# A change to a kernel

A Trainium2 kernel in raw Bass for eight cores. Each change is traced through the code before it is run; then its result is given, and at the end why.

## The inputs

From the reference program:

~~~python
kernel_name = 'mk_prb_d1_jaxref_1024_69aaa1'
~~~

The reference program's inputs, by name, type and shape, before any split over the cores:

~~~text
L0_attn_inputs: float32 [8, 8192, 1024]
L0_attn_ln1_g: float32 [1024]
L0_attn_ln1_b: float32 [1024]
L0_attn_ln2_g: float32 [1024]
L0_attn_ln2_b: float32 [1024]
L0_attn_tm_mix_k: float32 [1024]
L0_attn_tm_mix_v: float32 [1024]
L0_attn_tm_mix_r: float32 [1024]
L0_attn_tm_Wk: float32 [1024, 1024]
L0_attn_tm_Wv: float32 [1024, 1024]
L0_attn_tm_Wr: float32 [1024, 1024]
L0_attn_time_decay: float32 [1024]
L0_attn_time_first: float32 [1024]
L0_attn_Wo: float32 [1024, 1024]
L0_attn_cm_mix_k: float32 [1024]
L0_attn_cm_mix_r: float32 [1024]
L0_attn_cm_Wk: float32 [1024, 4096]
L0_attn_cm_Wv: float32 [4096, 1024]
L0_attn_cm_Wr: float32 [1024, 1024]
L0_ffn_W1: float32 [4096, 1024]
L0_ffn_b1: float32 [4096]
L0_ffn_W2: float32 [1024, 4096]
L0_ffn_b2: float32 [1024]
~~~

## The kernel

This version passes the check below. Parts that the changes do not touch are left out, as marked.

~~~python
import numpy as np
from collections import defaultdict
from contextlib import ExitStack
import concourse.bass as bass
import concourse.mybir as mybir
from concourse.bass_utils import run_bass_kernel_spmd
F32 = mybir.dt.float32
BF16 = mybir.dt.bfloat16
I8 = mybir.dt.int8
AF = mybir.ActivationFunctionType
ALU = mybir.AluOpType
AX = mybir.AxisListType.X
E = 1024
FF = 4096
EC = E // 128
FC = FF // 128
NT = 512
T_TOTAL = 8192
N_CORES = 8
LN0_EPS = 1e-5
LN_EPS = 1e-3
ENGS = ("tensor", "vector", "scalar", "sync", "gpsimd")
LAG = 4
NB_RING = 7
NB_EARLY = 4
BLOCK_NS = 1740.0
SUM_NS = 4200.0
WRITE_NS = 5200.0
LATE = 5
class Streams:
    OWN = {"tensor": "T", "vector": "V", "scalar": "S"}
    def __init__(self):
        self.ops = {k: [] for k in ENGS}
        self.count = defaultdict(int)
        self.seen = {k: defaultdict(int) for k in ENGS}
    def put(self, eng, fn, waits=(), sem="own", by=1):
        ws = []
        for tok in waits:
# ... lines 39 to 44 left out
        if sem == "own":
            sem = self.OWN.get(eng)
        if sem is not None:
            self.count[sem] += by
        self.ops[eng].append((ws, fn, sem, by))
        return (sem, self.count[sem]) if sem is not None else None
class Lanes:
    def __init__(self):
        self.pos = 0.0
        self.budget = 0.0
        self.lanes = []
        self.paced = None
    def start(self, prio, gen):
        lane = [prio, gen, 0.0]
        self.lanes.append(lane)
        self.lanes.sort(key=lambda x: x[0])
        return lane
    def step(self, lane):
        try:
            got = next(lane[1])
        except StopIteration:
            self.lanes.remove(lane)
            return None
        return got
    def pump(self):
        while self.budget > 0:
# ... lines 71 to 79 left out
            else:
                self.budget -= got
    def drain(self, lane, until=lambda: False):
        while lane in self.lanes and not until():
            ahead = next((x for x in self.lanes if x is not lane and x[0] < lane[0]), None)
            got = self.step(ahead if ahead is not None else lane)
            if got is not None and got > 0:
                self.budget -= got
        self.budget = max(self.budget, -3000.0)
    def pace(self, gen, every):
        self.paced = [gen, every, self.pos]
    def pace_out(self):
        if self.paced is not None:
            for _ in self.paced[0]:
                pass
            self.paced = None
    def advance(self, ns, used=0.0):
        self.pos += ns
        while self.paced is not None and self.paced[2] <= self.pos:
            self.paced[2] += self.paced[1]
            if next(self.paced[0], None) is None:
                self.paced = None
        self.budget += ns * 0.93 - used
        self.pump()
def build_program(t_total=T_TOTAL):
    n_tiles = t_total // NT
    nc = bass.Bass("TRN2", target_bir_lowering=False, dynamic_dma_scratch_size=4096)
    xS = nc.dram_tensor("xS", [n_tiles, 128, EC * NT], F32, kind="ExternalInput").ap()
    outS = nc.dram_tensor("outS", [n_tiles, 128, EC * NT], F32, kind="ExternalOutput").ap()
    xnS = nc.dram_tensor("xnS", [n_tiles, 128, EC * NT], BF16, kind="Internal").ap()
    resS = nc.dram_tensor("resS", [n_tiles, 128, EC * NT], F32, kind="Internal").ap()
    ROWS = {"wkvr": 8, "wo": 4, "cwr": 8, "cwk": 16, "cwv": 16, "w1t": 16, "w2t": 16}
    COLS = {"wkvr": 3072, "wo": 2048, "cwr": 1024, "cwk": 2048, "cwv": 2048,
            "w1t": 2048, "w2t": 2048}
    wdram, zdram = {}, {}
    for w in ROWS:
        wdram[w] = nc.dram_tensor(w, [ROWS[w] * 128, COLS[w]], F32, kind="ExternalInput").ap()
        zdram[w] = nc.dram_tensor("z" + w, [ROWS[w] * 128, COLS[w]], BF16, kind="Internal").ap()
    VEC = {"g1": EC, "b1v": EC, "g2": EC, "b2v": EC, "mk": EC, "mv": EC,
# ... lines 119 to 121 left out
    vdram = nc.dram_tensor("vecs", [128, n_vec], F32, kind="ExternalInput").ap()
    ctx = ExitStack()
    enter = ctx.enter_context
    def S(name, shape, dt=F32):
        return enter(nc.sbuf_tensor(name, shape, dt))
    vecs = S("vecs_s", [128, n_vec])
    cv, at = {}, 0
# ... lines 129 to 150 left out
    xk2 = S("xk2", [128, EC * NT], BF16)
    xr2 = S("xr2", [128, EC * NT], BF16)
    att = S("att", [128, EC * NT], BF16)
    big = S("big", [128, FC * NT], BF16)
    W4 = S("W4", [128, 4, NT + 1])
    SS = S("SS", [128, 2, NT])
    ND = S("ND", [128, 2, NT])
    ER = S("ER", [128, NT])
    GG = S("GG", [128, LATE * NT], BF16)
    TT = S("TT", [128, 3, 2 * NT])
    sq = TT.bitcast(BF16)
    hp = [S(f"hp{i}", [128, 2, NT + 1], BF16) for i in range(2)]
    MM = S("MM", [128, NT])
    R0 = S("R0", [128, NT])
    R01 = S("R01", [128, NT])
    R2 = S("R2", [128, NT])
    RC = [S(f"RC{i}", [128, NT]) for i in range(2)]
    RO = [S(f"RO{i}", [128, NT]) for i in range(3)]
    XC = [S(f"XC{i}", [128, NT]) for i in range(2)]
# ... lines 170 to 175 left out
    pb = [enter(nc.psum_tensor(f"pb{i}", [128, NT], F32)) for i in range(8)]
# ... lines 177 to 182 left out
    sems = {nm: enter(nc.semaphore("sem_" + nm)) for nm in semnames}
    st = Streams()
    ln = Lanes()
    def DVE(fn, *waits):
        return st.put("vector", fn, waits)
    def ACT(fn, *waits):
        return st.put("scalar", fn, waits)
    def PE(fn, waits=(), inc=True):
        return st.put("tensor", fn, waits, sem="own" if inc else None)
    def dma(eng, sem, out, in_, *waits):
        return st.put(eng, lambda e: e.dma_start(out=out, in_=in_), waits, sem=sem, by=16)
    def ck(t, c):
        return t[:, c * NT:(c + 1) * NT]
    def pair(t, p):
        return t[:, p * 2 * NT:(p + 1) * 2 * NT].rearrange("q (c n) -> q c n", c=2)
    def twice(t):
        return t[:].unsqueeze(1).broadcast_to([128, 2, NT])
    tk = {}
    bank_free = [[] for _ in range(8)]
    tk["const"] = dma("scalar", "CONST", vecs[:], vdram)
    x_in = {0: [dma("sync", f"XP{p}", x[:, p * 1024:(p + 1) * 1024], xS[0][:, p * 1024:(p + 1) * 1024])
                for p in range(4)]}
    for t, val in [(ones_bf, 1.0), (ones_f, 1.0), (hlast, 0.0), (h2last, 0.0), (carry, 0.0)] + \
            [(t, v) for v, t in cst.items()]:
        z = DVE(lambda v, t=t, val=val: v.memset(t[:], val))
    tk["init"] = DVE(lambda v: v.memset(carry[:, :, 0:1], -1.0e38), z)
    a = ACT(lambda s: s.activation(out=wdec[:], in_=cv["td"], func=AF.Exp), tk["const"], tk["init"])
    tk["wd0"] = DVE(lambda v: v.tensor_scalar_mul(out=wdec[:], in0=wdec[:], scalar1=-1.0), a)
    a = DVE(lambda v: v.tensor_add(cuw[:], wdec[:], cv["tf"]), tk["wd0"], tk["const"])
    tk["cuw"] = ACT(lambda s: s.activation(out=cuw[:], in_=cuw[:], func=AF.Exp), a)
    class Ring:
        def __init__(self, name, slots):
            self.name, self.slots, self.n, self.at = name, slots, len(slots), 0
            self.held = 0
            self.free = [[] for _ in slots]
    rA, rB, rC = Ring("A", ringA), Ring("B", ringB), Ring("C", ringC)
    rB.n = NB_EARLY
    RING = {"wkvr": rA, "cwr": rC}
    zready = {}
    prepared = {}
    plan = {"A": [("wkvr", g) for g in range(8)],
            "B": [("wo", r) for r in range(4)] + [("cwk", r) for r in range(16)]
            + [("cwv", r) for r in range(2 * (EC - LATE))],
            "C": [("cwr", c) for c in [*range(EC - LATE, EC), *range(EC - LATE)]]}
    def prepare(ring):
        w, row = plan[ring.name].pop(0)
        i = ring.at % ring.n
        ring.at += 1
        ring.held += 1
        slot = ring.slots[i]
        rows = slice(row * 128, (row + 1) * 128)
        ready = dma("gpsimd", f"G{ring.name}{i}", slot[:], wdram[w][rows, :], *ring.free[i])
        back = dma("sync", f"W{ring.name}{i}", zdram[w][rows, :], slot[:], ready)
        zready[(w, row)] = [back]
        prepared[(w, row)] = (slot, ready, ring, i, back)
    def refill(*rings):
        for ring in rings:
            while plan[ring.name] and ring.held < ring.n:
                prepare(ring)
    ahead = {}
    def fetch(w, row):
        if (w, row) in prepared:
            return prepared.pop((w, row))
        if (w, row) in ahead:
            return ahead.pop((w, row))
        ring = RING.get(w, rB)
        assert ring.held < ring.n
        i = ring.at % ring.n
        ring.at += 1
        ring.held += 1
        slot = ring.slots[i]
        rows = slice(row * 128, (row + 1) * 128)
        sem = f"{ring.name}{i}"
        assert len(zready[(w, row)]) == (2 if w in ("w1t", "w2t") else 1)
        ready = dma("sync", sem, slot[:], zdram[w][rows, :], *ring.free[i], *zready[(w, row)])
        return slot, ready, ring, i, None
    def prefetch(w, row):
        ahead[(w, row)] = fetch(w, row)
    def release(unit, tok):
        ring, i, back = unit[2:]
        ring.free[i] = [tok, back]
        ring.held -= 1
        refill(ring)
    def block(bank, slot, col, rhs, start, stop, *waits):
        w = list(waits)
        if start:
            w += bank_free[bank]
        tok = None
        for k in range(8):
            tok = PE(lambda t, k=k: t.matmul(pb[bank][:], slot[:, col + k * 128:col + (k + 1) * 128],
                                             rhs[k], start=start and k == 0, stop=stop and k == 7),
                     w if k == 0 else (), inc=k == 7)
        return tok
    short = {"banks": [2, 3, 4, 5, 6, 7], "at": 0}
    def short_bank():
        bk = short["banks"][short["at"] % len(short["banks"])]
        short["at"] += 1
        return bk
    xn_st = {}
    big_free = [[] for _ in range(4)]
    def ln0_stats(j):
        a0, b0 = TT[:, 0, :], TT[:, 1, :]
        t1 = DVE(lambda v: v.tensor_add(a0, x[:, 0:1024], x[:, 1024:2048]), *x_in[j][:2],
                 tk.get("sq_free"))
        yield 1220.0
        t2 = DVE(lambda v: v.tensor_add(b0, x[:, 2048:3072], x[:, 3072:4096]), *x_in[j][2:])
        yield 1220.0
        t3 = DVE(lambda v: v.tensor_add(a0, a0, b0), t1, t2)
        yield 1300.0
        t4 = DVE(lambda v: v.tensor_add(TT[:, 0, 0:NT], TT[:, 0, 0:NT], TT[:, 0, NT:2 * NT]), t3)
        yield 750.0
        yield -2500.0
        bk = short_bank()
        t5 = PE(lambda t: t.matmul(pb[bk][:], ones_f[:], TT[:, 0, 0:NT], start=True, stop=True),
                [t4, *bank_free[bk]])
        ln.pos += 900.0
        m0 = ACT(lambda s: s.activation(out=MM[:], in_=pb[bk][:], func=AF.Copy, scale=1.0 / E),
                 t5, tk.get("d_done"), tk.get("ln2_done"))
        bank_free[bk] = [m0]
        yield -2500.0
        d = []
        for p in range(4):
            d.append(DVE(lambda v, p=p: v.tensor_sub(pair(x, p), pair(x, p), twice(MM)), m0))
            yield 1220.0
        tk["d_done"] = d[-1]
        s = None
        for p in range(4):
            s = ACT(lambda s_, p=p: s_.activation(out=sq[:].rearrange("q a n -> q (a n)")[:, p * 1024:(p + 1) * 1024],
                                                  in_=x[:, p * 1024:(p + 1) * 1024], func=AF.Square), d[p], t5)
        yield -4500.0
        bk2 = short_bank()
        sqv = sq[:].rearrange("q a n -> q (a n)")
        for c in range(EC):
            t6 = PE(lambda t, c=c: t.matmul(pb[bk2][:], ones_bf[:], ck(sqv, c), start=c == 0, stop=c == EC - 1),
                    [s, *bank_free[bk2]] if c == 0 else (), inc=c == EC - 1)
        ln.pos += BLOCK_NS
        tk["sq_free"] = t6
        a1 = ACT(lambda s_: s_.activation(out=R0[:], in_=pb[bk2][:], func=AF.Ln, scale=1.0 / E, bias=LN0_EPS),
                 t6, tk.get("ln0_done"), tk.get("norm_done"))
        a2 = ACT(lambda s_: s_.activation(out=R01[:], in_=pb[bk2][:], func=AF.Ln, scale=(1.0 + LN_EPS) / E,
                                          bias=LN0_EPS * LN_EPS))
        bank_free[bk2] = [a2]
        ACT(lambda s_: s_.activation(out=R0[:], in_=R0[:], func=AF.Exp, scale=-0.5), a1)
        tk[f"rstd{j}"] = ACT(lambda s_: s_.activation(out=R01[:], in_=R01[:], func=AF.Exp, scale=-0.5), a2)
    hp_free = [None, None]
    tt_free = [None, None]
    hp_at = {"n": 0}
    def shift_mix(src_tok, p, gname, bname, last, src):
        i = hp_at["n"] % 2
        hp_at["n"] += 1
        h = hp[i]
        a0 = ACT(lambda s: s.copy(out=h[:, :, 0:1], in_=last[:, 2 * p:2 * p + 2].unsqueeze(2)),
                 hp_free[i], tk["init"], tk["const"])
        for c in range(2):
            a1 = ACT(lambda s, c=c: s.activation(out=h[:, c, 1:NT + 1], in_=src[:, c, :], func=AF.Identity,
                                                 scale=cv[gname][:, 2 * p + c:2 * p + c + 1],
                                                 bias=cv[bname][:, 2 * p + c:2 * p + c + 1]), src_tok)
        a2 = ACT(lambda s: s.copy(out=last[:, 2 * p:2 * p + 2].unsqueeze(2), in_=h[:, :, NT:NT + 1]), a0, a1)
        return h, i, a2
    def mix(h, i, ready, p, outs, first):
        tc = TT[:, 2, :].rearrange("q (c n) -> q c n", c=2)
        t = DVE(lambda v: v.tensor_sub(tc, h[:, :, 1:NT + 1], h[:, :, 0:NT]), ready,
                tk.get("mixed"))
        yield 1300.0
        for mname, dst in outs:
            for c in range(2):
                m = DVE(lambda v, c=c, mname=mname, dst=dst: v.scalar_tensor_tensor(
                    out=ck(dst, 2 * p + c), in0=tc[:, c, :], scalar=cv[mname][:, 2 * p + c:2 * p + c + 1],
                    in1=h[:, c, 0:NT], op0=ALU.mult, op1=ALU.add), t, *first)
                yield 760.0
        hp_free[i] = m
        tk["mixed"] = m
    mixer = {"hold": False, "busy": False}
    def ln0_mix(j):
        pend = None
        kvr_free = [tk.get("kvr_done")]
        outs = [("mk", xk), ("mv", xv), ("mr", xr)]
        for p in range(4):
            if mixer["hold"]:
                if pend is not None:
                    yield from mix(*pend, outs, kvr_free)
                    pend = None
                mixer["busy"] = False
                while mixer["hold"]:
                    yield -2000.0
            mixer["busy"] = True
            ta = TT[:, p % 2, :].rearrange("q (c n) -> q c n", c=2)
            ts = DVE(lambda v, p=p, ta=ta: v.tensor_mul(ta, pair(x, p), twice(R01)),
                     tk[f"rstd{j}"], tt_free[p % 2], tk.get("sq_free"))
            nxt = (*shift_mix(ts, p, "g1", "b1v", hlast, ta), p)
            tt_free[p % 2] = nxt[2]
            yield 1220.0
            if pend is not None:
                yield from mix(*pend, outs, kvr_free)
            else:
                yield -2500.0
            pend = nxt
        yield from mix(*pend, outs, kvr_free)
        mixer["busy"] = False
        tk["ln0_done"] = ts
        tk[f"mix{j}"] = tk["mixed"]
    def ln0_norm(j):
        cur = xn[j % 2]
        for p in range(4):
            tn = DVE(lambda v, p=p: v.tensor_mul(pair(cur, p), pair(x, p), twice(R0)),
                     tk[f"rstd{j}"], tk.get(f"x2_free{j % 2}"))
            yield 1220.0
        tk["norm_done"] = tn
        xn_st[j] = dma("gpsimd", f"XN{j % 2}", xnS[j], cur[:], tn)
    def load_x(j):
        if j < n_tiles:
            x_in[j] = [dma("gpsimd", "X", x[:], xS[j], tk["ln0_done"], tk["norm_done"])] * 4
    def ln0_apply(j):
        yield from ln0_mix(j)
        yield from ln0_norm(j)
        load_x(j + 1)
    def ln2_apply(t, s1, s2, bk1, bk2):
        cur = xn[t % 2]
        a1 = ACT(lambda s: s.activation(out=MM[:], in_=pb[bk1][:], func=AF.Copy, scale=1.0 / E), s1,
                 tk.get("ln2_done"), tk.get("d_done"))
        a2 = ACT(lambda s: s.activation(out=R2[:], in_=pb[bk1][:], func=AF.Square, scale=1.0 / E))
        bank_free[bk1] = [a2]
        yield -900.0
        v1 = DVE(lambda v: v.scalar_tensor_tensor(out=R2[:], in0=pb[bk2][:], scalar=1.0 / E, in1=R2[:],
                                                  op0=ALU.mult, op1=ALU.subtract), a2, s2)
        bank_free[bk2] = [v1]
        a3 = ACT(lambda s: s.activation(out=R2[:], in_=R2[:], func=AF.Ln, bias=LN_EPS), v1)
        a4 = ACT(lambda s: s.activation(out=R2[:], in_=R2[:], func=AF.Exp, scale=-0.5), a3)
        yield 760.0
        pend = None
        free2 = [tk.get("cwk_done"), tk.get("cwr_done"), tk.get("w1_done")]
        for p in range(5):
            if p < 4:
                ta = TT[:, p % 2, :].rearrange("q (c n) -> q c n", c=2)
                t1 = DVE(lambda v, p=p, ta=ta: v.tensor_sub(ta, pair(cur, p), twice(MM)), a1,
                         tt_free[p % 2], s2, tk.get("sq_free"))
                yield 1220.0
                t2 = DVE(lambda v, ta=ta: v.tensor_mul(ta, ta, twice(R2)), t1, a4)
                nxt = (*shift_mix(t2, p, "g2", "b2v", h2last, ta), p)
                tt_free[p % 2] = nxt[2]
                yield 1300.0
            if pend is not None:
                for cost in mix(*pend, [("cmk", xk2), ("cmr", xr2)], free2):
                    yield cost
            elif p == 0:
                yield -2000.0
            pend = nxt
        tk["ln2_done"] = t2
        tk["mix2"] = tk["mixed"]
        mixer["hold"] = False
    wk = {}
    def wkv(t, g, kb, vb, rb, ktok, vtok, rtok):
        now, old = slice(1, NT + 1), slice(0, NT)
        w_b = wdec[:, g:g + 1].broadcast_to([128, NT])
        c0 = DVE(lambda v: v.tensor_copy(out=W4[:, 0:3, 0:1], in_=carry[:, g, 0:3].unsqueeze(2)),
                 wk.get("w4_free"), tk["init"], wk.get("carry_out"))
        p = DVE(lambda v: v.tensor_tensor_scan(out=W4[:, 0, now], data0=w_b, data1=pb[kb][:],
                                               initial=carry[:, g, 0:1], op0=ALU.add, op1=ALU.max),
                ktok, wk.get("carry_out"), tk["wd0"], wk.get("w4_free"))
        yield 1290.0
        d0 = DVE(lambda v: v.scalar_tensor_tensor(out=W4[:, 3, now], in0=W4[:, 0, old],
                                                  scalar=wdec[:, g:g + 1], in1=W4[:, 0, now],
                                                  op0=ALU.add, op1=ALU.subtract), p, c0)
        yield 800.0
        d1 = DVE(lambda v: v.tensor_sub(W4[:, 2, now], pb[kb][:], W4[:, 0, now]), p)
        bank_free[kb] = [d1]
        yield 700.0
        ex = ACT(lambda s: s.activation(out=W4[:, 2:4, now], in_=W4[:, 2:4, now], func=AF.Exp), d0, d1)
        er = ACT(lambda s: s.activation(out=ER[:], in_=pb[rb][:], func=AF.Exp, scale=-1.0), rtok, wk.get("er_free"))
        bank_free[rb] = [er]
        if wk.get("last") is not None:
            wk["last"]()
            yield 700.0
        yield -1500.0
        bv = DVE(lambda v: v.tensor_mul(W4[:, 1, now], W4[:, 2, now], pb[vb][:]), ex, vtok)
        bank_free[vb] = [bv]
        wk["banks"] = (t, g)
        yield 700.0
        s2 = DVE(lambda v: v.tensor_tensor_scan(out=SS[:, 1, :], data0=W4[:, 2, old], data1=W4[:, 3, now],
                                                initial=carry[:, g, 4:5], op0=ALU.add, op1=ALU.mult), ex, c0)
        yield 1290.0
        s1 = DVE(lambda v: v.tensor_tensor_scan(out=SS[:, 0, :], data0=W4[:, 1, old], data1=W4[:, 3, now],
                                                initial=carry[:, g, 3:4], op0=ALU.add, op1=ALU.mult), bv)
        yield 1350.0
        DVE(lambda v: v.tensor_copy(out=carry[:, g, 0:3].unsqueeze(2), in_=W4[:, 0:3, NT:NT + 1]), bv)
        nd = DVE(lambda v: v.scalar_tensor_tensor(out=ND[:], in0=W4[:, 1:3, now], scalar=cuw[:, g:g + 1],
                                                  in1=SS[:], op0=ALU.mult, op1=ALU.add), s1, tk["cuw"], wk.get("nd_free"))
        wk["carry_out"] = DVE(lambda v: v.tensor_copy(out=carry[:, g, 3:5].unsqueeze(2), in_=SS[:, :, NT - 1:NT]), s1)
        wk["w4_free"] = wk["carry_out"]
        yield 1350.0
        de = DVE(lambda v: v.scalar_tensor_tensor(out=ND[:, 1, :], in0=ER[:], scalar=1.0, in1=ND[:, 1, :],
                                                  op0=ALU.add, op1=ALU.mult), nd, er)
        wk["er_free"] = de
        yield 800.0
        l1 = ACT(lambda s: s.activation(out=ND[:, 1, :], in_=ND[:, 1, :], func=AF.Ln), de)
        l2 = ACT(lambda s: s.activation(out=ND[:, 1, :], in_=ND[:, 1, :], func=AF.Exp, scale=-1.0), l1)
        def last():
            wk["nd_free"] = tk["att"] = DVE(lambda v: v.tensor_mul(ck(att, g), ND[:, 0, :], ND[:, 1, :]), l2,
                                            tk.get("wo_done"))
            wk["last"] = None
        wk["last"] = last
        if g == EC - 1:
            yield -2500.0
            last()
            yield 700.0
    wkv_lanes = []
    def kvr_group(t, g):
        unit = fetch("wkvr", g)
        if t == 1 and g + 1 < EC:
            prefetch("wkvr", g + 1)
        toks = []
        prev = wkv_lanes[-1] if wkv_lanes else None
        if prev is not None:
            ln.drain(prev, lambda: wk.get("banks") == wk["begun"])
        for i, (bk, src) in enumerate(((5, xk), (6, xv), (7, xr))):
            toks.append(block(bk, unit[0], i * 1024, [ck(src, k) for k in range(8)], True, True,
                              unit[1], tk[f"mix{t}"]))
            ln.advance(BLOCK_NS)
        release(unit, toks[-1])
        tk["kvr_done"] = toks[-1]
        def run():
            for cost in wkv(t, g, 5, 6, 7, *toks):
                yield cost
        if prev is not None and prev in ln.lanes:
            ln.drain(prev)
        wk["begun"] = (t, g)
        wkv_lanes.append(ln.start(1, run()))
    ro_free = [None] * 3
    ro_at = {"n": 0}
    xc_free = [None, None]
    xc_at = {"n": 0}
    to_free = [None, None]
    ti_free = [None] * 3
    staged = {"at": 0}
    def tern_load(w, n):
        i = staged["at"] % 3
        staged["at"] += 1
        row, half = n // 2, n % 2
        tok = dma("gpsimd", f"TI{i}", tin[i][:], wdram[w][row * 128:(row + 1) * 128, half * 1024:(half + 1) * 1024],
                  ti_free[i])
        return i, tok
    def tern_blocks(w, after=lambda n: None):
        ahead = [tern_load(w, 0), tern_load(w, 1)]
        for n in range(32):
            after(n - 1)
            if n + 2 < 32:
                ahead.append(tern_load(w, n + 2))
            yield n, ahead.pop(0)
        after(31)
    def tern_sum(w, base):
        for n, (i, tok) in tern_blocks(w):
            o = n % 2
            xc_free[o] = ti_free[i] = tk["acc"] = ACT(
                lambda s, i=i, o=o, n=n: s.activation(out=tout[o][:], in_=tin[i][:], func=AF.Abs,
                                                      accum_out=acc[:, base + n:base + n + 1]),
                tok, xc_free[o])
            yield 1
    def tern_scale():
        for col in range(2):
            r = DVE(lambda v, col=col: v.tensor_reduce(out=tsum[:, col:col + 1], in_=acc[:, 32 * col:32 * col + 32],
                                                       axis=AX, op=ALU.add), tk["acc"])
        yield 1
        bk = short_bank()
        m = PE(lambda t: t.matmul(pb[bk][:, 0:2], ones_f[:], tsum[:], start=True, stop=True),
               [r, *bank_free[bk]])
        a = DVE(lambda v: v.tensor_scalar(out=inv[:], in0=pb[bk][:, 0:2], scalar1=1.0 / (E * FF), scalar2=1e-8,
                                          op0=ALU.mult, op1=ALU.max), m)
        bank_free[bk] = [a]
        tk["inv"] = DVE(lambda v: v.reciprocal(out=inv[:], in_=inv[:]), a)
        yield 1
    def tern_write(w, col):
        scaled = {}
        def clip(n):
# ... lines 556 to 567 left out
        for n, (i, tok) in tern_blocks(w, clip):
# ... lines 569 to 571 left out
    def tern_run():
        yield from tern_sum("w1t", 0)
        yield from tern_sum("w2t", 32)
        ln.paced[1] = WRITE_NS
        yield from tern_scale()
        yield from tern_write("w1t", 0)
        yield from tern_write("w2t", 1)
    gel = {}
    def load_xnf(f):
        tk[f"xnf{f}"] = dma("gpsimd", "XNF", xk2[:], xnS[f], xn_st[f], tk.get("cwk_done"), tk.get("w1_done"))
    res_tok = {}
    def w1_stage(f):
        short["banks"], short["at"] = [2, 3, 4, 5, 6, 7], 0
        unit = None
        for m in range(FC):
            if m % 2 == 0:
                unit = fetch("w1t", m // 2)
            bk = short_bank()
            tok = block(bk, unit[0], (m % 2) * 1024, [ck(xk2, k) for k in range(8)], True, True,
                        unit[1], tk[f"xnf{f}"])
            if m % 2:
                release(unit, tok)
            gel[m] = ACT(lambda s, m=m, bk=bk: s.activation(out=ck(big, m), in_=pb[bk][:], func=AF.Gelu,
                                                            bias=cv["b1f"][:, m:m + 1]), tok, *big_free[m // 8])
            bank_free[bk] = [gel[m]]
            ln.advance(BLOCK_NS)
        tk["w1_done"] = tok
    def res_load(f, c):
        r = ro_at["n"] % 3
        ro_at["n"] += 1
        q = xc_at["n"] % 2
        xc_at["n"] += 1
        a = dma("gpsimd", f"RL{r}", RO[r][:], resS[f][:, c * NT:(c + 1) * NT], ro_free[r], res_tok[(f, c)])
        b = dma("gpsimd", f"XC{q}", XC[q][:], xS[f][:, c * NT:(c + 1) * NT], xc_free[q])
        return r, a, q, b
    def w2_stage(f):
        held = [res_load(f, 0), res_load(f, 1)]
        unit = None
        for c in range(EC):
            bk = c % 2
            for q in range(4):
                if q % 2 == 0:
                    unit = fetch("w2t", 2 * c + q // 2)
                tok = block(bk, unit[0], (q % 2) * 1024, [ck(big, 8 * q + k) for k in range(8)], q == 0, q == 3,
                            unit[1], gel[8 * q + 7])
                if q % 2:
                    release(unit, tok)
                if c == EC - 1:
                    big_free[q] = [tok]
                if q < 3:
                    ln.advance(BLOCK_NS)
            r, a, xq, bx = held.pop(0)
            e1 = DVE(lambda v, r=r, c=c, bk=bk: v.scalar_tensor_tensor(
                out=RO[r][:], in0=pb[bk][:], scalar=cv["b2f"][:, c:c + 1], in1=RO[r][:],
                op0=ALU.add, op1=ALU.add), tok, a)
            bank_free[bk] = [e1]
            e2 = DVE(lambda v, r=r, xq=xq: v.tensor_add(RO[r][:], RO[r][:], XC[xq][:]), e1, bx)
            xc_free[xq] = e2
            ro_free[r] = dma("gpsimd", f"RS{r}", outS[f][:, c * NT:(c + 1) * NT], RO[r][:], e2)
            if c + 2 < EC:
                held.append(res_load(f, c + 2))
            ln.advance(BLOCK_NS, 1550.0)
    def wo_stage(t):
        short["banks"], short["at"] = [2, 3, 4, 5, 6, 7], 0
        cur = xn[t % 2]
        unit = None
        ev = None
        for c in range(EC):
            if c % 2 == 0:
                unit = fetch("wo", c // 2)
            bk = short_bank()
            tok = block(bk, unit[0], (c % 2) * 1024, [ck(att, k) for k in range(8)], True, True, unit[1], tk["att"])
            if c % 2:
                release(unit, tok)
            ev = DVE(lambda v, c=c, bk=bk: v.tensor_add(ck(cur, c), ck(cur, c), pb[bk][:]), tok, xn_st[t])
            bank_free[bk] = [ev]
            if c % 2:
                p = c // 2
                s = ACT(lambda s_, p=p: s_.activation(
                    out=xk2[:, p * 1024:(p + 1) * 1024], in_=cur[:, p * 1024:(p + 1) * 1024], func=AF.Square),
                    ev, tk.get("w1_done"), tk.get("cwk_done"))
            ln.advance(BLOCK_NS, 750.0)
        tk["wo_done"] = tok
        return ev, s
    mix_lanes = []
    def ln2_stats(t, ev, s):
        cur = xn[t % 2]
        bk1, bk2 = short_bank(), short_bank()
        for c in range(EC):
            s1 = PE(lambda t_, c=c: t_.matmul(pb[bk1][:], ones_bf[:], ck(cur, c), start=c == 0, stop=c == EC - 1),
                    [ev, *bank_free[bk1]] if c == 0 else (), inc=c == EC - 1)
        ln.advance(BLOCK_NS)
        for c in range(EC):
            s2 = PE(lambda t_, c=c: t_.matmul(pb[bk2][:], ones_bf[:], ck(xk2, c), start=c == 0, stop=c == EC - 1),
                    [s, *bank_free[bk2]] if c == 0 else (), inc=c == EC - 1)
        ln.advance(BLOCK_NS)
        mixer["hold"] = True
        for lane in mix_lanes:
            ln.drain(lane, lambda: not mixer["busy"])
        return ln.start(0, ln2_apply(t, s1, s2, bk1, bk2))
    sqr = {}
    rl_free = [None, None]
    def cwk_block(m, unit):
        bk = short_bank()
        tok = block(bk, unit[0], (m % 2) * 1024, [ck(xk2, k) for k in range(8)], True, True, unit[1], tk["mix2"])
        if m % 2:
            release(unit, tok)
        i = m % 2
        a1 = ACT(lambda s, i=i, bk=bk: s.activation(out=RC[i][:], in_=pb[bk][:], func=AF.Relu), tok, rl_free[i])
        bank_free[bk] = [a1]
        sqr[m] = ACT(lambda s, i=i, m=m: s.activation(out=ck(big, m), in_=RC[i][:], func=AF.Square), a1,
                     *big_free[m // 8])
        rl_free[i] = sqr[m]
        tk["cwk_done"] = tok
        ln.advance(BLOCK_NS)
    gate_free = [None]
    def cwr_block(c, keep=False):
        unit = fetch("cwr", c)
        bk = short_bank()
        tok = block(bk, unit[0], 0, [ck(xr2, k) for k in range(8)], True, True, unit[1], tk["mix2"])
        release(unit, tok)
        i = c % 2
        out = ck(GG, c - EC + LATE) if keep else RC[i][:]
        a1 = ACT(lambda s, i=i, bk=bk: s.activation(out=RC[i][:], in_=pb[bk][:], func=AF.Exp, scale=-1.0), tok, rl_free[i])
        bank_free[bk] = [a1]
        a2 = ACT(lambda s, i=i: s.activation(out=RC[i][:], in_=RC[i][:], func=AF.Ln, bias=1.0), a1)
        a3 = ACT(lambda s, i=i: s.activation(out=out, in_=RC[i][:], func=AF.Exp, scale=-1.0), a2, gate_free[0])
        if keep:
            rl_free[i] = a3
        tk["cwr_done"] = tok
        ln.advance(BLOCK_NS)
        return (None if keep else i), out, a3
    def cwv_block(t, c, q, unit, rc):
        bk = c % 2
        tok = block(bk, unit[0], (q % 2) * 1024, [ck(big, 8 * q + k) for k in range(8)], q == 0, q == 3,
                    unit[1], sqr[8 * q + 7])
        if q % 2:
            release(unit, tok)
        if c == EC - 1:
            big_free[q] = [tok]
        if q < 3:
            ln.advance(BLOCK_NS)
            return
        i, gate, a3 = rc
        r = ro_at["n"] % 3
        ro_at["n"] += 1
        e1 = DVE(lambda v, r=r: v.tensor_mul(RO[r][:], pb[bk][:], gate), tok, a3, ro_free[r])
        bank_free[bk] = [e1]
        if i is None:
            gate_free[0] = e1
        else:
            rl_free[i] = e1
        e2 = DVE(lambda v, r=r: v.tensor_add(RO[r][:], RO[r][:], ck(xn[t % 2], c)), e1)
        tk[f"x2_free{t % 2}"] = e2
        ro_free[r] = dma("gpsimd", f"RS{r}", resS[t][:, c * NT:(c + 1) * NT], RO[r][:], e2)
        res_tok[(t, c)] = ro_free[r]
        ln.advance(BLOCK_NS, 1500.0)
    def value_part(t, chunks, gates, between=lambda: None):
        for c in chunks:
            between()
            rc = gates[c] if c in gates else cwr_block(c)
            for q in range(4):
                between()
                if q % 2 == 0:
                    unit = fetch("cwv", 2 * c + q // 2)
                cwv_block(t, c, q, unit, rc)
    def channel_stage(t, chunks, first, every, hooks):
        short["banks"], short["at"] = [2, 3, 4], 0
        n = 0
        left = list(range(EC)) if t + 1 < n_tiles else []
        def between():
            nonlocal n
            if n in hooks:
                hooks[n]()
            if left and n >= first and (n - first) % every == 0:
                kvr_group(t + 1, left.pop(0))
            n += 1
        for m in range(FC):
            between()
            if m % 2 == 0:
                unit = fetch("cwk", m // 2)
            cwk_block(m, unit)
        if t + 1 - LAG >= 0:
            load_xnf(t + 1 - LAG)
        gates = {}
        for c in range(len(chunks), EC):
            between()
            gates[c] = cwr_block(c, keep=True)
        value_part(t, chunks, gates, between)
        while left:
            kvr_group(t + 1, left.pop(0))
        return gates
    def finish_lanes():
        for lane in list(ln.lanes):
            ln.drain(lane)
    refill(rA, rB)
    ln.drain(ln.start(2, ln0_stats(0)))
    ln.drain(ln.start(2, ln0_mix(0)))
    lane_n = ln.start(2, ln0_norm(0))
    lane_s = None
    for g in range(EC):
        kvr_group(0, g)
        if g == 0:
            ln.drain(lane_n)
            load_x(1)
        if g == 4:
            lane_s = ln.start(3, ln0_stats(1))
    refill(rC)
    for t in range(LAG):
        ln.drain(wkv_lanes[-1])
        ln.drain(lane_s)
        mix_lanes[:] = [ln.start(2, ln0_mix(t + 1))] if t else []
        if t == 1:
            for r in range(4):
                prefetch("wo", r)
            plan["B"] = [("cwv", r) for r in range(2 * (EC - LATE), 16)]
        ev, s = wo_stage(t)
        lane2 = ln2_stats(t, ev, s)
        if t:
            value_part(t - 1, range(EC - LATE, EC), gates)
        ln.drain(lane2)
        if t == 1:
            ln.pace(tern_run(), SUM_NS)
        if t == 0:
            mix_lanes[:] = [ln.start(2, ln0_mix(t + 1))]
        lane_n = ln.start(2, ln0_norm(t + 1))
        first, every = (16, 5) if t == 0 else (11, 5) if t < LAG - 1 else (11, 7)
        def mixed(t=t, lane=mix_lanes[0]):
            if t == 0:
                prefetch("wkvr", 0)
            ln.drain(lane)
        def normed(t=t, lane=lane_n):
            ln.drain(lane)
            load_x(t + 2)
        def stats(t=t):
            nonlocal lane_s
            lane_s = ln.start(3, ln0_stats(t + 2))
        hooks = {first: mixed, first + 4: normed, first + 16: stats}
        gates = channel_stage(t, range(EC if t == LAG - 1 else EC - LATE), first, every, hooks)
    finish_lanes()
    for t in range(LAG, n_tiles):
        f = t - LAG
        apply0 = ln.start(2, ln0_apply(t + 1)) if t + 1 < n_tiles else None
        w1_stage(f)
        ev, s = wo_stage(t)
        if apply0 is not None:
            ln.drain(apply0)
        lane2 = ln2_stats(t, ev, s)
        if f == 0:
            ln.pace_out()
            rB.n = NB_RING
            xc_free[:] = to_free
            for i in range(3):
                rB.free[NB_EARLY + i] = [ti_free[i]]
        w2_stage(f)
        ln.drain(lane2)
        def stats_next(t=t):
            if t + 2 < n_tiles:
                ln.start(3, ln0_stats(t + 2))
        channel_stage(t, range(EC), 0, 9, {24: stats_next})
        finish_lanes()
    for f in range(max(n_tiles - LAG, 0), n_tiles):
        w1_stage(f)
        if f + 1 < n_tiles:
            load_xnf(f + 1)
        w2_stage(f)
    st.put("gpsimd", lambda g: g.engine_nop(),
           [(f"RS{r}", st.count[f"RS{r}"]) for r in range(3)], sem=None)
    with nc.Block() as blk:
        def realize(name):
            def body(eng):
                for ws, fn, sem, by in st.ops[name]:
                    for s, v in ws:
                        eng.wait_ge(sems[s], v)
                    ins = fn(eng)
                    if sem is not None:
                        ins.then_inc(sems[sem], by)
            return body
# ... lines 850 to 852 left out
        blk.sync(realize("sync"))
        blk.gpsimd(realize("gpsimd"))
    ctx.close()
    return nc
def _blocks(w, kc, mb):
    a = np.asarray(w, dtype=np.float32).reshape(kc, 128, mb, 128)
    return np.ascontiguousarray(a.transpose(2, 1, 0, 3).reshape(mb, 128, kc * 128))
def _pairs(b):
    n, p, c = b.shape
    return np.ascontiguousarray(b.reshape(n // 2, 2, p, c).transpose(0, 2, 1, 3).reshape(n // 2 * p, 2 * c))
def _halves(b):
    n, p, c = b.shape
    return np.ascontiguousarray(b.reshape(n, p, 2, c // 2).transpose(0, 2, 1, 3).reshape(n * 2 * p, c // 2))
def _vec_layout(v):
    n = v.shape[0] // 128
    return np.ascontiguousarray(v.reshape(n, 128).T)
def _x_stream(x2d, t_total=T_TOTAL):
    n_tiles = t_total // NT
    a = x2d.T.reshape(EC, 128, n_tiles, NT)
    return np.ascontiguousarray(a.transpose(2, 1, 0, 3).reshape(n_tiles, 128, EC * NT))
def _x_unstream(s, t_total=T_TOTAL):
    n_tiles = t_total // NT
    a = s.reshape(n_tiles, 128, EC, NT).transpose(2, 1, 0, 3)
    return np.ascontiguousarray(a.reshape(E, t_total).T)
_prog_cache = {}
def _prep_weights(inp):
    f32 = lambda a: np.asarray(a, dtype=np.float32)
    kvr = [_blocks(f32(inp[k]), 8, 8) for k in ("L0_attn_tm_Wk", "L0_attn_tm_Wv", "L0_attn_tm_Wr")]
    return {
        "wkvr": np.ascontiguousarray(np.concatenate(kvr, axis=2).reshape(8 * 128, 3072)),
        "wo": _pairs(_blocks(f32(inp["L0_attn_Wo"]), 8, 8)),
        "cwr": np.ascontiguousarray(_blocks(f32(inp["L0_attn_cm_Wr"]), 8, 8).reshape(8 * 128, 1024)),
        "cwk": _pairs(_blocks(f32(inp["L0_attn_cm_Wk"]), 8, 32)),
        "w1t": _pairs(_blocks(f32(inp["L0_ffn_W1"]).T, 8, 32)),
        "cwv": _halves(_blocks(f32(inp["L0_attn_cm_Wv"]), 32, 8)),
        "w2t": _halves(_blocks(f32(inp["L0_ffn_W2"]).T, 32, 8)),
    }
def _prep_vecs(inp):
    names = {"g1": "L0_attn_ln1_g", "b1v": "L0_attn_ln1_b", "g2": "L0_attn_ln2_g", "b2v": "L0_attn_ln2_b",
             "mk": "L0_attn_tm_mix_k", "mv": "L0_attn_tm_mix_v", "mr": "L0_attn_tm_mix_r",
             "cmk": "L0_attn_cm_mix_k", "cmr": "L0_attn_cm_mix_r", "td": "L0_attn_time_decay",
             "tf": "L0_attn_time_first", "b2f": "L0_ffn_b2", "b1f": "L0_ffn_b1"}
    return {"vecs": np.concatenate([_vec_layout(np.asarray(inp[v], dtype=np.float32)) for v in names.values()], axis=1)}
# ... lines 896 to 901 left out
):
    x = np.asarray(L0_attn_inputs, dtype=np.float32)
    B, T, E_ = x.shape
# ... lines 905 to 933 left out
~~~

## The check

Each version is built for the chip and then run in the instruction-level simulator with its race detector on. The run must end, and the outputs must be finite and agree with the reference within bounds. A version can fail by a data race, a semaphore race, a deadlock, NaN or inf, wrong values, a read of memory that it has not written, or a refusal by the build. The simulator fills memory that was never written with NaN and refuses most reads of bytes that still belong to an earlier tile.

## Change 1, to the kernel above

~~~diff
--- before.py
+++ after.py
@@ -231,7 +231,7 @@
         ring.held += 1
         slot = ring.slots[i]
         rows = slice(row * 128, (row + 1) * 128)
-        ready = dma("gpsimd", f"G{ring.name}{i}", slot[:], wdram[w][rows, :], *ring.free[i])
+        ready = dma("gpsimd", f"G{ring.name}{i}", slot[:], wdram[w][rows, :], *ring.free[i], *x_in[0])
         back = dma("sync", f"W{ring.name}{i}", zdram[w][rows, :], slot[:], ready)
         zready[(w, row)] = [back]
         prepared[(w, row)] = (slot, ready, ring, i, back)
@@ -273,6 +273,19 @@
                                              rhs[k], start=start and k == 0, stop=stop and k == 7),
                      w if k == 0 else (), inc=k == 7)
         return tok
+    def rounds(jobs, parts):
+        done = {}
+        for at, (ks, ready) in enumerate(parts):
+            for bank, slot, col, rhs, loaded in jobs:
+                for k in ks:
+                    w = [ready] if k == ks[0] else []
+                    if at == 0 and k == ks[0]:
+                        w += [loaded, *bank_free[bank]]
+                    tok = PE(lambda t, bank=bank, slot=slot, col=col, rhs=rhs, k=k: t.matmul(
+                        pb[bank][:], slot[:, col + k * 128:col + (k + 1) * 128], rhs[k], start=k == 0, stop=k == 7),
+                        w, inc=k == 7)
+                done[bank] = tok
+        return done
     short = {"banks": [2, 3, 4, 5, 6, 7], "at": 0}
     def short_bank():
         bk = short["banks"][short["at"] % len(short["banks"])]
@@ -317,13 +330,12 @@
                     [s, *bank_free[bk2]] if c == 0 else (), inc=c == EC - 1)
         ln.pos += BLOCK_NS
         tk["sq_free"] = t6
-        a1 = ACT(lambda s_: s_.activation(out=R0[:], in_=pb[bk2][:], func=AF.Ln, scale=1.0 / E, bias=LN0_EPS),
-                 t6, tk.get("ln0_done"), tk.get("norm_done"))
-        a2 = ACT(lambda s_: s_.activation(out=R01[:], in_=pb[bk2][:], func=AF.Ln, scale=(1.0 + LN_EPS) / E,
-                                          bias=LN0_EPS * LN_EPS))
-        bank_free[bk2] = [a2]
-        ACT(lambda s_: s_.activation(out=R0[:], in_=R0[:], func=AF.Exp, scale=-0.5), a1)
-        tk[f"rstd{j}"] = ACT(lambda s_: s_.activation(out=R01[:], in_=R01[:], func=AF.Exp, scale=-0.5), a2)
+        for r, key, scale, eps in ((R01, "rstd", (1.0 + LN_EPS) / E, LN0_EPS * LN_EPS), (R0, "rstd0", 1.0 / E, LN0_EPS)):
+            a1 = ACT(lambda s_, r=r, scale=scale, eps=eps: s_.activation(
+                out=r[:], in_=pb[bk2][:], func=AF.Ln, scale=scale, bias=eps),
+                t6, tk.get("ln0_done"), tk.get("norm_done"))
+            tk[f"{key}{j}"] = ACT(lambda s_, r=r: s_.activation(out=r[:], in_=r[:], func=AF.Exp, scale=-0.5), a1)
+        bank_free[bk2] = [a1]
     hp_free = [None, None]
     tt_free = [None, None]
     hp_at = {"n": 0}
@@ -385,7 +397,7 @@
         cur = xn[j % 2]
         for p in range(4):
             tn = DVE(lambda v, p=p: v.tensor_mul(pair(cur, p), pair(x, p), twice(R0)),
-                     tk[f"rstd{j}"], tk.get(f"x2_free{j % 2}"))
+                     tk[f"rstd0{j}"], tk.get(f"x2_free{j % 2}"))
             yield 1220.0
         tk["norm_done"] = tn
         xn_st[j] = dma("gpsimd", f"XN{j % 2}", xnS[j], cur[:], tn)
@@ -424,6 +436,7 @@
             if pend is not None:
                 for cost in mix(*pend, [("cmk", xk2), ("cmr", xr2)], free2):
                     yield cost
+                tk[f"mix2_{pend[3]}"] = tk["mixed"]
             elif p == 0:
                 yield -2000.0
             pend = nxt
@@ -477,7 +490,7 @@
         l1 = ACT(lambda s: s.activation(out=ND[:, 1, :], in_=ND[:, 1, :], func=AF.Ln), de)
         l2 = ACT(lambda s: s.activation(out=ND[:, 1, :], in_=ND[:, 1, :], func=AF.Exp, scale=-1.0), l1)
         def last():
-            wk["nd_free"] = tk["att"] = DVE(lambda v: v.tensor_mul(ck(att, g), ND[:, 0, :], ND[:, 1, :]), l2,
+            wk["nd_free"] = tk[f"att{g}"] = DVE(lambda v: v.tensor_mul(ck(att, g), ND[:, 0, :], ND[:, 1, :]), l2,
                                             tk.get("wo_done"))
             wk["last"] = None
         wk["last"] = last
@@ -488,8 +501,6 @@
     wkv_lanes = []
     def kvr_group(t, g):
         unit = fetch("wkvr", g)
-        if t == 1 and g + 1 < EC:
-            prefetch("wkvr", g + 1)
         toks = []
         prev = wkv_lanes[-1] if wkv_lanes else None
         if prev is not None:
@@ -499,6 +510,8 @@
                               unit[1], tk[f"mix{t}"]))
             ln.advance(BLOCK_NS)
         release(unit, toks[-1])
+        if t == 1 and g + 2 < EC:
+            prefetch("wkvr", g + 2)
         tk["kvr_done"] = toks[-1]
         def run():
             for cost in wkv(t, g, 5, 6, 7, *toks):
@@ -631,16 +644,25 @@
             if c + 2 < EC:
                 held.append(res_load(f, c + 2))
             ln.advance(BLOCK_NS, 1550.0)
-    def wo_stage(t):
+    def wo_stage(t, split=False):
         short["banks"], short["at"] = [2, 3, 4, 5, 6, 7], 0
         cur = xn[t % 2]
-        unit = None
-        ev = None
+        rhs = [ck(att, k) for k in range(8)]
+        units, early = {}, {}
+        if split:
+            for r in range(3):
+                units[r] = fetch("wo", r)
+            early = rounds([(2 + c, units[c // 2][0], (c % 2) * 1024, rhs, units[c // 2][1]) for c in range(6)],
+                           [(range(7), tk["att6"]), ((7,), tk["att7"])])
         for c in range(EC):
-            if c % 2 == 0:
-                unit = fetch("wo", c // 2)
+            if c % 2 == 0 and c // 2 not in units:
+                units[c // 2] = fetch("wo", c // 2)
+            unit = units[c // 2]
             bk = short_bank()
-            tok = block(bk, unit[0], (c % 2) * 1024, [ck(att, k) for k in range(8)], True, True, unit[1], tk["att"])
+            if c in (0, 1, 2, 3, 4, 5) and split:
+                tok = early[bk]
+            else:
+                tok = block(bk, unit[0], (c % 2) * 1024, rhs, True, True, unit[1], tk["att7"])
             if c % 2:
                 release(unit, tok)
             ev = DVE(lambda v, c=c, bk=bk: v.tensor_add(ck(cur, c), ck(cur, c), pb[bk][:]), tok, xn_st[t])
@@ -650,6 +672,8 @@
                 s = ACT(lambda s_, p=p: s_.activation(
                     out=xk2[:, p * 1024:(p + 1) * 1024], in_=cur[:, p * 1024:(p + 1) * 1024], func=AF.Square),
                     ev, tk.get("w1_done"), tk.get("cwk_done"))
+            if split and c == 3:
+                mixer["hold"] = True
             ln.advance(BLOCK_NS, 750.0)
         tk["wo_done"] = tok
         return ev, s
@@ -671,11 +695,21 @@
         return ln.start(0, ln2_apply(t, s1, s2, bk1, bk2))
     sqr = {}
     rl_free = [None, None]
+    def cwk_first():
+        units = [fetch("cwk", r) for r in range(3)]
+        done = rounds([(2 + m, units[m // 2][0], (m % 2) * 1024, [ck(xk2, k) for k in range(8)], units[m // 2][1])
+                       for m in range(6)], [((2 * p, 2 * p + 1), tk[f"mix2_{p}"]) for p in range(4)])
+        for m in range(6):
+            if m % 2:
+                release(units[m // 2], done[2 + m])
+            cwk_evict(m, 2 + m, done[2 + m])
     def cwk_block(m, unit):
         bk = short_bank()
         tok = block(bk, unit[0], (m % 2) * 1024, [ck(xk2, k) for k in range(8)], True, True, unit[1], tk["mix2"])
         if m % 2:
             release(unit, tok)
+        cwk_evict(m, bk, tok)
+    def cwk_evict(m, bk, tok):
         i = m % 2
         a1 = ACT(lambda s, i=i, bk=bk: s.activation(out=RC[i][:], in_=pb[bk][:], func=AF.Relu), tok, rl_free[i])
         bank_free[bk] = [a1]
@@ -735,7 +769,7 @@
                 if q % 2 == 0:
                     unit = fetch("cwv", 2 * c + q // 2)
                 cwv_block(t, c, q, unit, rc)
-    def channel_stage(t, chunks, first, every, hooks):
+    def channel_stage(t, chunks, first, every, hooks, split=False):
         short["banks"], short["at"] = [2, 3, 4], 0
         n = 0
         left = list(range(EC)) if t + 1 < n_tiles else []
@@ -746,7 +780,10 @@
             if left and n >= first and (n - first) % every == 0:
                 kvr_group(t + 1, left.pop(0))
             n += 1
-        for m in range(FC):
+        if split:
+            cwk_first()
+            n = 6
+        for m in range(n, FC):
             between()
             if m % 2 == 0:
                 unit = fetch("cwk", m // 2)
@@ -777,15 +814,18 @@
         if g == 4:
             lane_s = ln.start(3, ln0_stats(1))
     refill(rC)
+    prefetch("wkvr", 0)
+    prefetch("wkvr", 1)
     for t in range(LAG):
         ln.drain(wkv_lanes[-1])
-        ln.drain(lane_s)
+        if t:
+            ln.drain(lane_s)
         mix_lanes[:] = [ln.start(2, ln0_mix(t + 1))] if t else []
         if t == 1:
             for r in range(4):
                 prefetch("wo", r)
             plan["B"] = [("cwv", r) for r in range(2 * (EC - LATE), 16)]
-        ev, s = wo_stage(t)
+        ev, s = wo_stage(t, True)
         lane2 = ln2_stats(t, ev, s)
         if t:
             value_part(t - 1, range(EC - LATE, EC), gates)
@@ -793,12 +833,11 @@
         if t == 1:
             ln.pace(tern_run(), SUM_NS)
         if t == 0:
+            ln.drain(lane_s)
             mix_lanes[:] = [ln.start(2, ln0_mix(t + 1))]
         lane_n = ln.start(2, ln0_norm(t + 1))
-        first, every = (16, 5) if t == 0 else (11, 5) if t < LAG - 1 else (11, 7)
-        def mixed(t=t, lane=mix_lanes[0]):
-            if t == 0:
-                prefetch("wkvr", 0)
+        first, every = (16, 4) if t == 0 else (12, 4) if t < LAG - 1 else (12, 6)
+        def mixed(lane=mix_lanes[0]):
             ln.drain(lane)
         def normed(t=t, lane=lane_n):
             ln.drain(lane)
@@ -807,7 +846,7 @@
             nonlocal lane_s
             lane_s = ln.start(3, ln0_stats(t + 2))
         hooks = {first: mixed, first + 4: normed, first + 16: stats}
-        gates = channel_stage(t, range(EC if t == LAG - 1 else EC - LATE), first, every, hooks)
+        gates = channel_stage(t, range(EC if t == LAG - 1 else EC - LATE), first, every, hooks, True)
     finish_lanes()
     for t in range(LAG, n_tiles):
         f = t - LAG
~~~

### Trace

1. The hunks, in order.
   - `prepare`: the gpsimd load also waits on `*x_in[0]`.
   - `rounds`: new helper that interleaves several k=8 chains over several PSUM banks.
   - `ln0_stats`: R01 is made first, then R0, with a new token `rstd0{j}`. `ln0_norm` waits on it.
   - `ln2_apply`: sets `mix2_{p}`.
   - `wkv`: token `att` becomes `att{g}`.
   - `kvr_group`: the prefetch moves after the release and goes two ahead.
   - `wo_stage(split)`: chunks 0 to 5 go to banks 2 to 7 through `rounds`; the hold is set at c == 3.
   - `cwk_first` and `cwk_evict`: the first six cwk chunks go to banks 2 to 7.
   - `channel_stage(split)`: starts at n = 6.
   - Main loop: wkvr 0 and 1 are prefetched early. `ln.drain(lane_s)` at t = 0 moves from before `wo_stage` to after `ln.drain(lane2)`. The `first`/`every` values change.

2. `prepare`: `x_in[0]` is the four XP loads on sync, issued before anything else and without waits. `load_x` replaces `x_in[j]` for later j only. The gpsimd wait is always met, so this adds no cycle.

3. `rounds`: for wo the parts are range(7) on `att6` and (7,) on `att7`. Each bank gets start at k = 0 and stop at k = 7. Can one start destroy another chain's bits? The Trainium skill states that a clear covers one 2 KiB bank, and the six chains sit in six banks, each pb being one bank. At part 0 each job waits on `ready`, `loaded` and `bank_free[bank]`; at later parts it waits on `ready`. Only k = 7 increments, so `done[bank]` ends as a real token. For cwk the parts are (0,1) to (6,7) on `mix2_0` to `mix2_3`; `pend` is `(h, i, a2, p)`, so `pend[3]` is p. All four keys exist once lane2 has drained.

4. `rstd0{j}` gives "rstd00", "rstd01" and so on, against "rstd0", "rstd1". Do the names collide? "rstd0" has no digit after the 0 and "rstd10" differs from "rstd010", so no. Both Ln reads of bk2 are covered by the last a1 in the in-order ACT queue, and `bank_free[bk2] = [a1]` is that one. Each Exp waits on its own a1.

5. Rings. wkvr 0 and 1 are fetched after group 7 released its slot, so held is 2. In t = 1, group g is released before g + 2 is fetched, so held stays at 2. The passing code also held two (g and g + 1), so the assertion stands. wo takes units 0 to 2, then unit 3 after releases, within `NB_EARLY` = 4. cwk_first takes three of four.

6. `wo_stage(split)` relies on `short_bank()` giving 2 to 7 for c = 0 to 5. A stats lane calling `short_bank()` in that loop would shift the index and make `early[bk]` the wrong chunk. For t ≥ 1 lane_s is drained first. For t = 0 it is not, so its progress must be followed. Part of `pump` is left out; what is visible is that it runs while `budget > 0` and subtracts each cost.

7. lane_s is started after `kvr_group(0, 4)` with priority 3. In groups 5 to 7, the drain of the previous wkv lane (1290+800+700+700+700) puts the budget at the clamp -3000. Three advances add 1618 each: -1382, 236, then a wkv step of 1290, -1054, 564, then a wkv step of 1350. The wkv lane has priority 1 and still has steps left, so lane_s gets none. `ln.drain(wkv_lanes[-1])` at t = 0 then consumes over 9000 and leaves -3000.

8. `wo_stage(0, True)`: each `advance(BLOCK_NS, 750.0)` adds 868. After c = 0, 1, 2: -2132, -1264, -395. After c = 3: 473, and the only lane is lane_s, so it emits t1 (1220), leaving -747. After c = 4: 121, t2, leaving -1099. After c = 5: -231. After c = 6: 637, t3 (1300), leaving -663. After c = 7: 206, t4 (750), leaving -544. No `short_bank()` call has been made, so the suspicion of step 6 closes on this count.

9. What state is lane_s in now? t1 to t4 of `ln0_stats(1)` are in the vector queue, and their result sits in `TT[:, 0, 0:NT]`. The reader t5 (`ones_f`, `TT[:, 0, 0:NT]`) is not yet emitted. `ln2_stats` takes banks 4 and 5. Its first advance gives 1074, and the lane's next step is `yield -2500.0`, a pause. The second advance moves `pos` by only 1740, less than 2500. So t5 is still missing when `ln.start(0, ln2_apply(...))` runs.

10. `ln.drain(lane2)` runs `ln2_apply(0)` to its end, since no lane has priority below 0. It writes `ta = TT[:, p % 2, :]`: p = 0 and 2 write `TT[:, 0, :]`, p = 1 and 3 write `TT[:, 1, :]`. Its waits are a1, `tt_free[p % 2]`, s2 and `tk.get("sq_free")`. The last is t6 of stats(0), since stats(1) has not set it. None stands for t5 of stats(1).

11. Only then does `if t == 0: ln.drain(lane_s)` emit t5, with waits `[t4, *bank_free[bk]]`. The index is 10, so bk is 6 and its `bank_free` is the ev of c = 4. On PE, t5 sits right behind the s2 matmuls. On the vector engine, the first `tensor_sub` into `TT[:, 0, :]` comes after t4 and waits for s2, not for t5. Thus the PE read of `TT[:, 0, 0:NT]` and the vector writes there have no order either way. Whichever lands first, the mean for tile 1 may be taken from ln2 data. The Trainium skill says the engines run independently and only semaphores order them.

12. Does this depend on the unseen `pump` lines? To escape, lane_s would have to be either unstarted or past t6 before lane2. Ten advances add over 10000 to a floor of -3000, so it starts. Finishing needs 9370 of budget and pauses of 2500, 2500 and 4500 behind priority-1 lanes, so it does not finish. Had the squares in `sq`, which alias `TT[:, 0:2, :]`, been emitted in time but not t6, which reads them, t6 would meet the same overlap. The old `ln.drain(lane_s)` before `wo_stage(0)` was the only thing that kept the two users of TT apart; for t ≥ 1 it remains.

13. Remaining places. `att7` and `att6` are set by `last()` of groups 7 and 6 before wo. At t = 0 `mix_lanes` is empty, so the early hold stops nothing, and `ln2_apply` clears it. In `channel_stage` bank 2 is reused at m = 6 behind a1 of m = 0. clip and `tern_write` are partly left out and are not touched.

14. Weighing: the bank, ring and token rewrites hold. The moved drain leaves `ln0_stats(1)` half emitted across `ln2_apply(0)`, sharing TT without a wait. The first thing met should be an unordered PE read against a vector write of `TT[:, 0, 0:NT]` at tile 0, reported by the race detector before any comparison of values, which would probably be wrong as well. The forecast is a data race.

Verdict before the run: it fails with a data race (chance of passing: 10 in 100).

### Result

The version failed with a data race.

~~~text
RaceCondition: Single-core race (core 0)
WRITE(TT) without proper synchronization with prior op READ(TT) which is PE instruction #282, but this WRITE is only synchronized with PE instructions through #281.
Prior Instruction I-372 :  PE Matmult out=[dt.float32@pb6_set:[[512, 128], [1, 512]]] in=[dt.float32@TT_set:[[3072, 128], [1, 512]], dt.float32@ones_f_set:[[128, 128], [1, 128]]] start_tensor_calc=True stop_tensor_calc=True tile_size=(128, 128) tile_position=(0, 0)  update:S[sem_T]++1
Current Instruction I-25228 : DVE TensorTensor out=[dt.float32@TT_set:[[3072, 128], [1, 1024]]] in=[dt.bfloat16@xn0_set:[[4096, 128], [1, 1024]], dt.float32@MM_set:[[512, 128], [0, 2], [1, 512]]] op=AluOpType.subtract  update:S[sem_V]++1
~~~

## Trying a fix

Steps 9 to 11 found it: PE #282 on `pb6` is `t5` of `ln0_stats(1)`, #281 is `s2`, and the DVE subtract on `xn0` and `MM` is `t1` of `ln2_apply(0)`. Draining `lane_s` between `wo_stage` and `ln2_stats` supplies `sq_free` and keeps the early wo.

~~~diff
--- before.py
+++ after.py
@@ -827,4 +827,6 @@
             plan["B"] = [("cwv", r) for r in range(2 * (EC - LATE), 16)]
         ev, s = wo_stage(t, True)
+        if t == 0:
+            ln.drain(lane_s)
         lane2 = ln2_stats(t, ev, s)
         if t:
@@ -834,5 +836,4 @@
             ln.pace(tern_run(), SUM_NS)
         if t == 0:
-            ln.drain(lane_s)
             mix_lanes[:] = [ln.start(2, ln0_mix(t + 1))]
         lane_n = ln.start(2, ln0_norm(t + 1))
~~~

`sq_free` becomes `t6` of `ln0_stats(1)`, behind `t5`, and `ln2_apply(0)` waits for it before writing `TT`; `d_done` likewise guards `MM`. The statistics take banks 4 and 5, `ln2_stats` takes 6 and 7, all with `bank_free` waits. Every wait still names an earlier entry, so no cycle appears. `early[bk]` still rests on the budget count of step 8, which is unchanged. The remaining risk is a hidden fault in the rings or in the split cwk part. Chance of passing: 84 in 100.

The patched version passed the check.

The pass confirms that draining `lane_s` before `ln2_stats` closes the race and uncovers no other fault in this check; no chip ran the patched version. It cures the fault: `t5` and `t6` of `ln0_stats(1)` are now emitted before `ln2_apply(0)` takes its tokens. It gives up an overlap, since the matmuls of `ln2_stats(0)` now queue on PE behind those of the statistics. The early wo of tile 0 stays.

## Why change 1 failed

The code decides the case: a token can cover only what was emitted before it was taken. In the passing kernel, the drain before `wo_stage(0)` had put t6 of stats(1) into `sq_free` before `ln2_apply(0)` read it.

A chip is exposed too: the Trainium skill calls unsynchronised access by two engines a real hazard, and the mean of tile 1 could be spoilt (not run).

The trace in hindsight. The forecast of the trace was right, by the true cause. Steps 9 to 11 decided it: t5 still unemitted when `ln2_apply(0)` starts, bank 6, and t5 directly behind s2. The message shows the last two and agrees with the first, and the pass of the patched version bears it out. One clause of step 11 is too wide: "Whichever lands first". If the read of t5 lands before the vector writes, the mean of tile 1 is right; it is spoilt only where a write lands on bytes that t5 has not yet read.

The PE count agrees: 9 for stats(0), 24 × 8 = 192 for kvr, 64 for wo and 16 for `ln2_stats`, in all 281. Also recounted: 4190 and 9680 for the wkv drains, 868.2 per wo advance, -544.4 after c = 7, 1073.8 in `ln2_stats`, 9370 to finish, and 10182 over ten advances.

Steps 7 to 9 assume how the partly unseen `pump` orders lanes and serves pauses; step 12 narrows that dependence. Bank 6 agrees with index 10, so no stray `short_bank()` call upset the bank order before t5 at t = 0, the doubt of step 6. The patched version leaves `wo_stage(0)` as it was and so still rests on that order.

To carry over. When a change moves the drain of a generator lane that shares a scratch buffer with another lane, find the point where the first lane can stop half emitted, and check that the other lane overwrites nothing that a reader emitted only afterwards still needs, since none of its waits can cover that reader.
